# A change to a kernel

A Trainium2 kernel in raw Bass. Each change is traced through the code before it is run; then its result is given, and at the end why.

## The reference

~~~python
import numpy as np
import jax
import jax.numpy as jnp
def _softmax(x, axis=-1):
    return jax.nn.softmax(x, axis=axis)
def _gelu(x):
    return jax.nn.gelu(x, approximate=True)
def _silu(x):
    return jax.nn.silu(x)
def _sigmoid(x):
    return jax.nn.sigmoid(x)
def _layernorm(x, axis=-1, eps=1e-05):
    m = jnp.mean(x, axis=axis, keepdims=True)
    v = jnp.var(x, axis=axis, keepdims=True)
    return (x - m) / jnp.sqrt(v + eps)
def _scatter_add(tgt, idx, src, axis=0):
    return tgt.at[idx].add(src)
def _segment_sum(src, seg, n):
    return jax.ops.segment_sum(src, seg, n)
kernel_name = 'mk_vit_tower_d1_tok_img2048_r4_e84625'
def setup_inputs(seed: int=0):
    np.random.seed(seed)
    _w = jnp.asarray
    def _rec_inputs():
        import jax
        import jax.numpy as jnp
        _rk = jax.random.key(seed)
        x = -0.00178296 + 0.498989 * jax.random.normal(jax.random.fold_in(_rk, 1), (32, 256, 64, 2), jnp.float32)
        return x
    x = _rec_inputs()
    def _L0_tok_setup():
        import jax, jax.numpy as jnp
        import numpy as np
        H, N, CCH, LLEN = (256, 64, 1, 512)
        key = jax.random.key(seed)
        k1, k2 = jax.random.split(key, 2)
        log_dt = jax.random.uniform(k1, (H,), jnp.float32, float(np.log(0.001)), float(np.log(0.1)))
        C = 0.5 * jax.random.normal(k2, (CCH, H, N, 2), jnp.float32)
        log_w_real = jnp.full((H, N), float(np.log(0.5)), jnp.float32)
        w_imag = jnp.broadcast_to(np.pi * jnp.arange(N, dtype=jnp.float32), (H, N)) + jnp.zeros((H, N), jnp.float32)
        return {'C': C, 'log_dt': log_dt, 'log_w_real': log_w_real, 'w_imag': w_imag, 'L': LLEN}
    _L0_tok_all = _L0_tok_setup()
    _L0_tok_in = {k: v for k, v in _L0_tok_all.items() if k in ('log_dt', 'log_w_real', 'w_imag')}
    del _L0_tok_all
    def _L0_attn_setup():
        import jax, jax.numpy as jnp
        import numpy as np
        key = jax.random.key(seed)
        B, C, N = (8, 64, 512)
        x = jax.random.normal(key, (B, C, N), dtype=jnp.float32)
        return {'x': x}
    _L0_attn_all = _L0_attn_setup()
    _L0_attn_in = {k: v for k, v in _L0_attn_all.items() if k in ()}
    del _L0_attn_all
    def _L0_ffn_setup():
        import jax, jax.numpy as jnp
        import numpy as np
        B, S, D, E, FF, TOPK = (4, 512, 512, 8, 128, 2)
        key = jax.random.key(seed)
        k0, k1, k2, k3, k4 = jax.random.split(key, 5)
        x = jax.random.normal(k0, (B, S, D), dtype=jnp.float32)
        router_w = jax.random.normal(k1, (E, D), dtype=jnp.float32) * 0.02
        w1 = jax.random.normal(k2, (E, D, FF), dtype=jnp.float32) * 0.02
        w2 = jax.random.normal(k3, (E, FF, D), dtype=jnp.float32) * 0.02
        w3 = jax.random.normal(k4, (E, D, FF), dtype=jnp.float32) * 0.02
        return {'x': x, 'router_w': router_w, 'w1': w1, 'w2': w2, 'w3': w3}
    _L0_ffn_all = _L0_ffn_setup()
    _L0_ffn_in = {k: v for k, v in _L0_ffn_all.items() if k in ('router_w', 'w1', 'w2', 'w3')}
    del _L0_ffn_all
    return {'x': x, 'L0_tok_log_dt': _L0_tok_in['log_dt'], 'L0_tok_log_w_real': _L0_tok_in['log_w_real'], 'L0_tok_w_imag': _L0_tok_in['w_imag'], 'L0_ffn_router_w': _L0_ffn_in['router_w'], 'L0_ffn_w1': _L0_ffn_in['w1'], 'L0_ffn_w2': _L0_ffn_in['w2'], 'L0_ffn_w3': _L0_ffn_in['w3']}
def reference(x, L0_tok_log_dt, L0_tok_log_w_real, L0_tok_w_imag, L0_ffn_router_w, L0_ffn_w1, L0_ffn_w2, L0_ffn_w3):
    import jax
    import jax.numpy as jnp
    def _L0_tok_ref(C, log_dt, log_w_real, w_imag, L):
        import jax, jax.numpy as jnp
        import numpy as np
        H, N, CCH, LLEN = (256, 64, 1, 512)
        dt = jnp.exp(log_dt)
        Cc = C[..., 0] + 1j * C[..., 1]
        w = -jnp.exp(log_w_real) + 1j * w_imag
        dtA = w * dt[:, None]
        K = dtA[:, :, None] * jnp.arange(L)
        Cm = Cc * (jnp.exp(dtA) - 1.0) / w
        K = jnp.einsum('chn,hnl->chl', Cm, jnp.exp(K))
        return 2 * K.real
    def _L0_attn_ref(x):
        import jax, jax.numpy as jnp
        import numpy as np
        scores = jnp.einsum('bci,bcj->bij', x, x)
        weights = jax.nn.softmax(scores, axis=-1)
        context = jnp.einsum('bij,bcj->bci', weights, x)
        return context
    def _L0_ffn_ref(x, router_w, w1, w2, w3):
        import jax, jax.numpy as jnp
        import numpy as np
        B, S, D, E, FF, TOPK = (4, 512, 512, 8, 128, 2)
        bsz, seq, dim = x.shape
        num_experts = router_w.shape[0]
        x_flat = x.reshape(-1, dim)
        expert_scores = x_flat @ router_w.T
        top_scores, selected = jax.lax.top_k(expert_scores, TOPK)
        top_scores = jax.nn.softmax(top_scores.astype(jnp.float32), axis=-1).astype(x.dtype)
        flat_expert_idx = selected.reshape(-1)
        num_tokens_per_expert = jnp.bincount(flat_expert_idx, length=num_experts)
        sorted_indices = jnp.argsort(flat_expert_idx, stable=True)
        scatter_indices = sorted_indices // TOPK
        x_gathered = x_flat[scatter_indices]
        scores_sorted = top_scores.reshape(-1)[sorted_indices]
        xb = x_gathered.astype(jnp.bfloat16)
        gs = num_tokens_per_expert.astype(jnp.int32)
        w1b = w1.astype(jnp.bfloat16)
        w2b = w2.astype(jnp.bfloat16)
        w3b = w3.astype(jnp.bfloat16)
        x1 = jax.lax.ragged_dot(xb, w1b, gs)
        x3 = jax.lax.ragged_dot(xb, w3b, gs)
        h = jax.nn.silu(x1) * x3
        routed = jax.lax.ragged_dot(h, w2b, gs).astype(x.dtype)
        weighted = routed * scores_sorted[:, None]
        out_flat = jnp.zeros_like(x_flat).at[scatter_indices].add(weighted)
        return out_flat.reshape(bsz, seq, dim)
    h = _L0_tok_ref(x, L0_tok_log_dt, L0_tok_log_w_real, L0_tok_w_imag, 512)
    h = h + _L0_attn_ref(_layernorm(h, axis=-1))
    h = h + _L0_ffn_ref(_layernorm(h, axis=-1), L0_ffn_router_w, L0_ffn_w1, L0_ffn_w2, L0_ffn_w3)
    return h
_drawn_inputs = setup_inputs
def setup_inputs(seed=0):
    import zlib
    import numpy as np
    out = dict(_drawn_inputs(seed))
    spreads = {'L0_tok_log_w_real': (-0.6931471824645996, 0.2)}
    factors = {'L0_ffn_router_w': 3.686, 'L0_ffn_w1': 3.312, 'L0_ffn_w2': 3.242, 'L0_ffn_w3': 3.251}
    for name, (base, spread) in spreads.items():
        noise = np.random.default_rng([zlib.crc32(name.encode()), seed]).standard_normal(out[name].shape)
        drawn = base * np.exp(spread * noise) if base else spread * noise
        out[name] = jnp.asarray(drawn.astype(out[name].dtype))
    for name, factor in factors.items():
        out[name] = (out[name] * factor).astype(out[name].dtype)
    return out
~~~

## The kernel

This version passes the check below. Parts that the changes do not touch are left out, as marked.

~~~python
import math
import concourse.bass as bass
from concourse import mybir
from contextlib import ExitStack
F32 = mybir.dt.float32
BF16 = mybir.dt.bfloat16
F16 = mybir.dt.float16
I32 = mybir.dt.int32
U32 = mybir.dt.uint32
ALU = mybir.AluOpType
ACT = mybir.ActivationFunctionType
AX_X = mybir.AxisListType.X
P = 128
FINE = 128
FINE_LO = 16
EPS = 1e-5
DMA = 16
TURN = 6.2831850
HALF_TURN = 3.1415925
ROUND = 12582912.0
LOG2E = 1.0 / math.log(2.0)
TWO_PI = 2.0 * math.pi
LN2_PARTS = (0.693359375, math.log(2.0) - 0.693359375)
TWO_PI_PARTS = (6.28125, 1.9340515136718750e-3, TWO_PI - 6.28125 - 1.9340515136718750e-3)
# ... lines 25 to 27 left out
GROUP = 8
class Chain:
    def __init__(self, engine, semaphore, start=0):
        self.engine, self.semaphore, self.start, self.count = engine, semaphore, start, 0
    def step(self, instruction, held=None):
        self.count += 1
        instruction.then_inc(self.semaphore, 1)
        self.engine.wait_ge(self.semaphore, self.start + self.count)
        if held is not None:
            self.engine.sem_inc(held, 1)
def transpose(nc, out, in_, ident, start=True, stop=True):
    return nc.tensor.matmul(out, in_, ident, is_transpose=True, start=start, stop=stop, skip_group_check=True)
# ... lines 40 to 64 stand in the diff
            G = nc.gpsimd
            chain = Chain(pool, pool_chain)
# ... lines 67 to 73 stand in the diff
            rest = T["router_t"][:]
            for part in range(3):
                now = T["router_parts"][:, :, part, :]
# ... lines 77 to 87 stand in the diff
            step = Chain(dve, v_chain).step
            def horner(q, r):
                step(V.tensor_scalar(q, r, TAYLOR[0], None, ALU.mult))
# ... lines 91 to 131 stand in the diff
                step(V.scalar_tensor_tensor(out=e, in0=e, scalar=2.0, in1=e, op0=ALU.add, op1=ALU.mult))
            dve.wait_ge(sines_ready, 1)
            s, sh, er, ei = (T[n][:] for n in ("s", "sh", "er", "ei"))
            step(V.tensor_tensor(sh, sh, sh, ALU.mult))
# ... lines 136 to 142 stand in the diff
            step(V.reciprocal(d, d))
            step(V.tensor_tensor(gr, ei, wi, ALU.mult))
            step(V.tensor_tensor(t, er, decay, ALU.mult))
            step(V.tensor_tensor(gr, gr, t, ALU.subtract))
            step(V.tensor_tensor(gi, ei, decay, ALU.mult))
            step(V.tensor_tensor(t, er, wi, ALU.mult))
            step(V.tensor_tensor(gi, gi, t, ALU.add))
            lo, hi = slice(0, N), slice(N, P)
            vr, vi = T["vr"], T["vi"]
            step(V.scalar_tensor_tensor(out=vr[lo, :], in0=gr[lo, :], scalar=2.0, in1=d[lo, :], op0=ALU.mult, op1=ALU.mult))
# ... lines 153 to 242 stand in the diff
                for p in range(2):
                    group(2 * i + p, p, False)
# ... lines 245 to 343 stand in the diff
                for p in range(2):
                    group(2 * i + p, p, False)
# ... lines 346 to 353 stand in the diff
    A, F, G_BANK, O_BANK = PS[0:2], PS[2:6], PS[6], PS[7]
    turned16 = PS[6][:].bitcast(F16)
    turned_b = PS[6][:].bitcast(BF16)
    weights_here = sem("weights_here")
    h_here = sem("h_here")
    x_turned = sem("x_turned")
    moments_ready = sem("moments_ready")
    scale_ready = sem("scale_ready")
    norm_ready = sem("norm_ready")
# ... lines 363 to 405 left out
    def run(engine, step):
        def at(t):
# ... lines 408 to 415 left out
    with nc.Block() as block:
        @block.sync
        def _(sp):
            def step(t, u, v, a):
                if a is not None:
                    sp.wait_ge(x_turned, HC * a)
                    sp.dma_start(W["h"][:], T["h_t"][:, bass.ds(a, 1), :, :].rearrange("a o m h -> a (o m) h"))\
                        .then_inc(h_here, DMA)
                for b, c in ((v, 1), (u, 0)):
                    if b is not None:
                        sp.wait_ge(result_ready, HC * b + c + 1)
                        sp.dma_start(out[bass.ds(b, 1), c * P:(c + 1) * P, :].rearrange("o p l -> (o p) l"),
                                     row(b, c)).then_inc(stored, DMA)
            run(sp, step)
            sp.wait_ge(stored, DMA * HC * B)
        @block.gpsimd
        def _(pool):
            G = nc.gpsimd
            for e in range(E):
                for w, name in enumerate(("w1", "w3")):
                    pool.dma_start(W["up"][:, :, e // HALF, w, (e % HALF) * P:(e % HALF + 1) * P],
                                   D[name][e, :, :].rearrange("(k p) f -> p k f", p=P)).then_inc(weights_here, DMA)
            pool.dma_start(W["down"][:], D["w2"].rearrange("e f d -> f e d")).then_inc(weights_here, DMA)
            def step(t, u, v, a):
                def norm(b, n, c):
                    count = norms(b, n, c)
                    scale = W["scale"][:, n, c:c + 1]
                    pool.wait_ge(moments_ready, count)
                    pool.sem_inc(pool_held, 1)
                    G.tensor_scalar(scale, W["moments"][:, n, c, 1:2], EPS, None, ALU.add).then_inc(scale_ready, 1)
                    pool.wait_ge(scale_ready, 2 * count - 1)
                    G.tensor_tensor(scale, scale, T["minus_half"][:], ALU.pow).then_inc(scale_ready, 1)
                    pool.wait_ge(scale_ready, 2 * count)
                    pool.sem_inc(pool_held, 1)
                    G.tensor_scalar(W["shift"][:, n, c:c + 1], W["moments"][:, n, c, 0:1], -1.0, scale,
                                    ALU.mult, ALU.mult).then_inc(norm_ready, 1)
                if a is not None:
                    for c in range(HC):
                        norm(a, 0, c)
                    for c in range(HC):
                        pool.wait_ge(x_hi_ready, HC * a + c + 1)
                        G.tensor_tensor(W["x_lo"][:, c, :], W["whole"][:, c, :], W["x_hi"][:, c, :], ALU.subtract)\
                            .then_inc(x_lo_ready, 1)
                if t is not None:
                    for c in range(HC):
                        norm(t, 1, c)
                    for c in range(HC):
                        pool.wait_ge(y_hi_ready, HC * t + c + 1)
                        G.tensor_tensor(W["y_lo"][:, c, :], W["whole"][:, c, :], W["y_hi"][:, c, :], ALU.subtract)\
                            .then_inc(y_lo_ready, 1)
            run(pool, step)
        @block.tensor
        def _(pe):
            mm = nc.tensor.matmul
            ident, ident16, ident_b = T["ident"][:], T["ident16"][:], T["ident_b"][:]
            def step(t, u, v, a):
                def scores(i):
# ... lines 473 to 478 left out
                    rows = slice(i * P, (i + 1) * P)
                    bank = A[min(i, 1)][:]
                    for c in range(HC):
                        hi, lo = W["x_hi"][:, c, :], W["x_lo"][:, c, :]
                        mm(bank, hi[:, rows], hi, start=(c == 0), stop=False)
                        mm(bank, hi[:, rows], lo, start=False, stop=False)
                        last = mm(bank, lo[:, rows], hi, start=False, stop=(c == HC - 1))
                    last.then_inc(scores_ready, 1)
                def turn_probs(i):
# ... lines 488 to 490 left out
                    for j in range(LC):
                        last = transpose(nc, A[i // 3][:, j * P:(j + 1) * P], W["probs"][:, i, j * P:(j + 1) * P],
                                         ident, start=(j == 0), stop=(j == LC - 1))
                    last.then_inc(probs_turned, 1)
                def turn_h(c):
                    if c == 0:
                        pe.wait_ge(h_here, DMA * (a + 1))
                    if t is not None:
                        pe.wait_ge(p_lo_ready, LC * t + c + 3)
                    for m in range(M):
                        last = transpose(nc, A[c][:, m * P:(m + 1) * P], W["h"][:, m, c * P:(c + 1) * P], ident,
                                         start=(m == 0), stop=(m == M - 1))
                    last.then_inc(x_turned, 1)
                def context(c):
# ... lines 505 to 508 left out
                    for j in range(LC):
                        hi, lo = W["xt_hi"][:, c, j, :], W["xt_lo"][:, c, j, :]
                        mm(A[c][:], hi, W["p_hi"][:, j, :], start=(j == 0), stop=False)
                        mm(A[c][:], hi, W["p_lo"][:, j, :], start=False, stop=False)
                        last = mm(A[c][:], lo, W["p_hi"][:, j, :], start=False, stop=(j == LC - 1))
                    last.then_inc(context_ready, 1)
                def turn_x(part, n, ready, turned):
# ... lines 516 to 518 left out
                    bank = A[n][:].bitcast(F16)
                    for c in range(HC):
                        for j in range(LC):
                            at = (c * LC + j) * P
                            last = transpose(nc, bank[:, at:at + P], W[part][:, c, j * P:(j + 1) * P], ident16)
                    last.then_inc(turned, 1)
                def turn_y(c):
# ... lines 526 to 531 left out
                    for n, part in enumerate(("y_hi", "y_lo")):
                        for k in range(LC):
                            at = (n * LC + k) * P
                            last = transpose(nc, turned16[:, at:at + P], W[part][:, c, k * P:(k + 1) * P], ident16)
                    last.then_inc(y_turned, 1)
                def router(c):
# ... lines 538 to 541 left out
                    for n in range(2):
                        for k in range(LC):
                            last = mm(O_BANK[:, c * width:(c + 1) * width], W["yt"][:, c, n, k, :],
# ... lines 545 to 626 left out
        def _(act):
            S = nc.scalar
            def step(t, u, v, a):
# ... lines 630 to 647 left out
                def normalise(n, b, c, source, hi, ready):
                    act.wait_ge(norm_ready, norms(b, n, c))
                    for to in ("whole", hi):
                        last = S.activation(W[to][:, c, :], source, ACT.Identity, bias=W["shift"][:, n, c:c + 1],
                                            scale=W["scale"][:, n, c:c + 1])
# ... lines 653 to 661 left out
                if u is not None:
                    act.wait_ge(gap_ready, u + 1)
                    S.activation(W["gap_exp"][:], W["gap"][:], ACT.Exp).then_inc(gap_exp_ready, 1)
# ... lines 665 to 687 left out
                if a is not None:
                    act.wait_ge(x_lo_turned, a + 1)
                    S.activation(W["xt_lo"][:], A[1][:].bitcast(F16).rearrange("j (c k n) -> j c k n", c=HC, k=LC),
                                 ACT.Copy).then_inc(xt_lo_ready, 1)
# ... lines 692 to 695 left out
        def _(dve):
            V = nc.vector
            GATE_STEPS = 8
            def step(t, u, v, a):
                def moments(n, b, c, source):
                    V.bn_stats(W["stats"][:, c, :], source).then_inc(stats_ready, 1)
                    dve.wait_ge(stats_ready, norms(b, n, c))
                    dve.sem_inc(dve_held, 1)
# ... lines 704 to 714 left out
                def probs_lo(i):
                    dve.wait_ge(p_hi_ready, LC * t + i + 1)
                    cols = slice(i * P, (i + 1) * P)
                    V.tensor_tensor(W["p_lo"][:, :, cols], A[i // 3][:].rearrange("j (k i) -> j k i", k=LC),
                                    W["p_hi"][:, :, cols], ALU.subtract).then_inc(p_lo_ready, 1)
# ... lines 720 to 723 left out
                def top_two():
                    dve.wait_ge(router_ready, u + 1)
                    V.tensor_reduce(W["logits"][:], O_BANK[:, 0:HC * 3 * E].rearrange("n (c s e) -> n c e s", c=HC, s=3),
                                    AX_X, ALU.add).then_inc(router_read, 1)
                    dve.wait_ge(router_read, u + 1)
                    dve.sem_inc(dve_held, 1)
                    V.max(W["top"][:, 0, :], W["logits"][:, 0, :])
                    gates.step(V.max(W["top"][:, 1, :], W["logits"][:, 1, :]))
                    V.tensor_tensor(W["gap"][:], W["top"][:, :, 1], W["top"][:, :, 0], ALU.subtract).then_inc(gap_ready, 1)
# ... lines 733 to 735 left out
                def gate():
# ... lines 737 to 740 left out
                    for c in range(HC):
                        for k in range(2):
                            last = V.tensor_scalar(W["picked"][:, k, c, :], T["expert_ids"][:], W["index_f"][:, c, k:k + 1],
# ... lines 744 to 746 left out
                def hidden(c, half):
                    dve.wait_ge(silu_ready, 4 * u + 2 * c + half + 1)
                    for e in range(HALF):
                        last = V.scalar_tensor_tensor(
# ... lines 751 to 753 left out
                    last.then_inc(hidden_ready, 1)
# ... lines 755 to 758 left out
                def add_context(c):
                    dve.wait_ge(context_ready, HC * t + c + 1)
                    V.tensor_tensor(row(t, c), A[c][:], row(t, c), ALU.add).then_inc(h2_ready, 1)
                    dve.wait_ge(h2_ready, HC * t + c + 1)
                    dve.sem_inc(dve_held, 1)
                    moments(1, t, c, row(t, c))
                def result(b, c):
                    dve.wait_ge(down_ready, HC * b + c + 1)
                    V.tensor_tensor(row(b, c), O_BANK[:], row(b, c), ALU.add).then_inc(result_ready, 1)
# ... lines 768 to 821 left out
def build(nc, D, out):
    B, H, L = out.shape
    N = D["w_imag"].shape[0]
    E, LD, FF = D["w1"].shape
    M = L // FINE
    HC, LC = H // P, L // P
    assert 2 * N == P and FF == P and LD == L and M * B == P
    with ExitStack() as ctx:
        def sem(name):
            return ctx.enter_context(nc.semaphore(name))
        def tiles(stack, shapes):
            return {n: stack.enter_context(nc.sbuf_tensor(n, shape, dt)) for n, (shape, dt) in shapes.items()}
        T = tiles(ctx, {
            "h_t": ([P, B, M, H], F32),
            "router_t": ([P, LC, E], F32), "router_parts": ([P, LC, 3, E], BF16),
            "ident": ([P, P], F32), "ident_b": ([P, P], BF16), "ident16": ([P, P], F16),
            "expert_ids": ([P, E], F32), "minus_half": ([P, 1], F32),
# ... lines 839 to 868 stand in the diff
                "up": ([P, LC, 2, 2, E // 2 * FF], BF16), "down": ([P, E, L], BF16), "h": ([P, M, H], F32),
                "whole": ([P, HC, L], F32), "x_hi": ([P, HC, L], F16), "x_lo": ([P, HC, L], F16),
                "xt_hi": ([P, HC, LC, P], F16), "xt_lo": ([P, HC, LC, P], F16),
                "probs": ([P, LC, L], F32), "p_hi": ([P, LC, L], F16), "p_lo": ([P, LC, L], F16),
                "y_hi": ([P, HC, L], F16), "y_lo": ([P, HC, L], F16),
                "yt": ([P, HC, 2, LC, P], F16), "silu": ([P, 2, 512], F32),
                "hidden": ([P, HC, E, FF], BF16), "hidden_t": ([P, HC, E, P], BF16),
                "stats": ([P, HC, 6], F32), "moments": ([P, 2, HC, 2], F32), "scale": ([P, 2, HC], F32),
# ... lines 877 to 883 left out
            tower(nc, D, T, W, PS, sem, out)
_OUT = (32, 256, 512)
def kernel(**inputs):
# ... lines 887 to 901 left out
    D = {n: nc.dram_tensor(f"in_{n}", a.shape, _mybir.dt.from_np(a.dtype), kind="ExternalInput").ap()
# ... lines 903 to 907 left out
~~~

## The check

Each version is built for the chip and then run in the instruction-level simulator with its race detector on. The run must end, and the outputs must be finite and agree with the reference within bounds. A version can fail by a data race, a semaphore race, a deadlock, NaN or inf, wrong values, a read of memory that it has not written, or a refusal by the build. The simulator fills memory that was never written with NaN and refuses most reads of bytes that still belong to an earlier tile.

## Change 1, to the kernel above

~~~diff
--- before.py
+++ after.py
@@ -40,25 +40,35 @@
 def build_tables(nc, D, T, sem):
     H = D["log_dt"].shape[0]
     N = D["w_imag"].shape[0]
-    M = T["coef_a"].shape[1]
+    M = T["coarse_a"].shape[1] + 1
+    POWERS = [a0 for a0 in range(FINE_LO)] + [FINE_LO * a1 for a1 in range(FINE // FINE_LO)] \
+        + [FINE * m for m in range(1, M)]
+    HI0 = FINE_LO
+    CO0 = HI0 + FINE // FINE_LO
+    ALL = len(POWERS)
     inputs_here = sem("inputs_here")
     consts_set = sem("consts_set")
     pool_chain = sem("pool_chain")
     v_chain = sem("v_chain")
+    turns_known = sem("turns_known")
     re_ready = sem("re_ready")
     angle_ready = sem("angle_ready")
-    coarse_angle_ready = sem("coarse_angle_ready")
+    decay_ready = sem("decay_ready")
+    lo_turns = sem("lo_turns")
+    hi_turns = sem("hi_turns")
     sines_ready = sem("sines_ready")
-    exps_ready = sem("exps_ready")
+    waves_ready = sem("waves_ready")
+    abs_ready = sem("abs_ready")
+    hi_scaled = sem("hi_scaled")
     with nc.Block() as block:
         @block.sync
         def _(sp):
+            sp.dma_start(T["logs"][:, 0:H],
+                         D["log_dt"].rearrange("(a h) -> a h", a=1).to_broadcast([P, H])).then_inc(inputs_here, DMA)
             for half in range(2):
                 rows = slice(half * N, (half + 1) * N)
                 sp.dma_start(T["w_imag"][rows, :], D["w_imag"][:, :]).then_inc(inputs_here, DMA)
-                sp.dma_start(T["logs"][rows, H:2 * H], D["log_w_real"][:, :]).then_inc(inputs_here, DMA)
-            sp.dma_start(T["logs"][:, 0:H],
-                         D["log_dt"].rearrange("(a h) -> a h", a=1).to_broadcast([P, H])).then_inc(inputs_here, DMA)
+                sp.dma_start(T["decay"][rows, :], D["log_w_real"][:, :]).then_inc(inputs_here, DMA)
             sp.dma_start(T["router_t"][:], D["router_t"].rearrange("(k p) e -> p k e", p=P)).then_inc(inputs_here, DMA)
         @block.gpsimd
         def _(pool):
@@ -67,7 +77,7 @@
             chain.step(G.memset(T["ident"][:], 0.0))
             chain.step(G.affine_select(out=T["ident"][:], in_=T["ident"][:], compare_op=ALU.not_equal, fill=1.0,
                                        base=0, pattern=[[-1, P]], channel_multiplier=1))
-            chain.step(G.iota(T["fine_int"][:], pattern=[[1, FINE]], base=0, channel_multiplier=0))
+            chain.step(G.iota(T["ids_int"][:], pattern=[[1, T["expert_ids"].shape[1]]], base=0, channel_multiplier=0))
             G.tensor_copy(T["ident_b"][:], T["ident"][:]).then_inc(consts_set, 1)
             G.tensor_copy(T["ident16"][:], T["ident"][:]).then_inc(consts_set, 1)
             pool.wait_ge(inputs_here, 6 * DMA)
@@ -77,11 +87,30 @@
                 chain.step(G.tensor_copy(now, rest))
                 if part < 2:
                     chain.step(G.tensor_tensor(rest, rest, now, ALU.subtract))
-            G.tensor_copy(T["fine"][:], T["fine_int"][:]).then_inc(consts_set, 1)
-            G.tensor_copy(T["expert_ids"][:], T["fine_int"][:, 0:T["expert_ids"].shape[1]]).then_inc(consts_set, 1)
-            chain.step(G.memset(T["minus_half"][:], -0.5))
-            chain.step(G.memset(T["quarter"][0:N, :], 0.25))
-            G.memset(T["quarter"][N:P, :], 0.0).then_inc(consts_set, 1)
+            G.tensor_copy(T["expert_ids"][:], T["ids_int"][:]).then_inc(consts_set, 1)
+            G.memset(T["minus_half"][:], -0.5).then_inc(consts_set, 1)
+            G.memset(T["quarter"][:], 0.5 * HALF_TURN).then_inc(consts_set, 1)
+            pool.wait_ge(turns_known, 1)
+            hi = slice(HI0, ALL)
+            for i in range(HI0, ALL):
+                G.tensor_scalar(T["frac"][:, i, :], T["turns"][:], float(POWERS[i]), None, ALU.mult)
+                last = G.tensor_scalar(T["whole"][:, i, :], T["turns"][:], float(POWERS[i]), ROUND, ALU.mult, ALU.add)
+            chain.step(last)
+            chain.step(G.tensor_scalar(T["whole"][:, hi, :], T["whole"][:, hi, :], ROUND, None, ALU.subtract))
+            G.tensor_tensor(T["frac"][:, hi, :], T["frac"][:, hi, :], T["whole"][:, hi, :], ALU.subtract)\
+                .then_inc(hi_turns, 1)
+            pool.wait_ge(waves_ready, 1)
+            hi = slice(HI0, CO0)
+            G.tensor_tensor(T["cosine"][:, hi, :], T["cosine"][:, hi, :], T["size"][:, hi, :], ALU.mult)
+            G.tensor_tensor(T["frac"][:, hi, :], T["frac"][:, hi, :], T["size"][:, hi, :], ALU.mult).then_inc(hi_scaled, 1)
+            co = slice(CO0, ALL)
+            G.tensor_tensor(T["coarse_a"][:], T["cosine"][:, co, :], T["size"][:, co, :], ALU.mult)
+            G.tensor_tensor(T["coarse_b"][:], T["frac"][:, co, :], T["size"][:, co, :], ALU.mult).then_inc(consts_set, 1)
+            pool.wait_ge(consts_set, 6)
+            G.tensor_scalar(T["coarse_b"][0:N, :, :], T["coarse_b"][0:N, :, :], -1.0, None, ALU.mult)
+            pool.wait_ge(waves_ready, 2)
+            G.tensor_tensor(T["lo_cos"][:], T["cosine"][:, 0:FINE_LO, :], T["size"][:, 0:FINE_LO, :], ALU.mult)\
+                .then_inc(consts_set, 1)
         @block.vector
         def _(dve):
             V = nc.vector
@@ -91,41 +120,39 @@
                 for c in TAYLOR[1:]:
                     step(V.scalar_tensor_tensor(out=q, in0=q, scalar=c, in1=r, op0=ALU.add, op1=ALU.mult))
             dve.wait_ge(inputs_here, 6 * DMA)
-            x, k, r, q, ki = (T[n][:] for n in ("logs", "k", "r", "q", "ki"))
+            x, k, r, dt, ki = (T[n][:] for n in ("logs", "k", "r", "dt", "ki"))
             step(V.tensor_scalar(k, x, LOG2E, ROUND, ALU.mult, ALU.add))
             step(V.tensor_scalar(k, k, ROUND, -126.0, ALU.subtract, ALU.max))
             step(V.tensor_scalar(k, k, 127.0, None, ALU.min))
             step(V.scalar_tensor_tensor(out=r, in0=k, scalar=-LN2_PARTS[0], in1=x, op0=ALU.mult, op1=ALU.add))
             step(V.scalar_tensor_tensor(out=r, in0=k, scalar=-LN2_PARTS[1], in1=r, op0=ALU.mult, op1=ALU.add))
-            horner(q, r)
+            horner(dt, r)
             step(V.tensor_scalar(ki, k, 127.0, None, ALU.add))
             step(V.tensor_scalar(ki, ki, 23, None, ALU.logical_shift_left))
-            step(V.scalar_tensor_tensor(out=q, in0=q, scalar=1.0, in1=ki.bitcast(F32), op0=ALU.add, op1=ALU.mult))
-            dt, decay = T["q"][:, 0:H], T["q"][:, H:2 * H]
-            re, im, wi = T["re"][:], T["im"][:], T["w_imag"][:]
-            V.tensor_tensor(im, wi, dt, ALU.mult)
+            step(V.scalar_tensor_tensor(out=dt, in0=dt, scalar=1.0, in1=ki.bitcast(F32), op0=ALU.add, op1=ALU.mult))
+            re, im, wi, decay, rad, turns = (T[n][:] for n in ("re", "im", "w_imag", "decay", "rad", "turns"))
+            step(V.tensor_tensor(im, wi, dt, ALU.mult))
+            step(V.tensor_scalar(k, im, 1.0 / TWO_PI, ROUND, ALU.mult, ALU.add))
+            step(V.tensor_scalar(k, k, ROUND, None, ALU.subtract))
+            step(V.scalar_tensor_tensor(out=rad, in0=k, scalar=-TWO_PI_PARTS[0], in1=im, op0=ALU.mult, op1=ALU.add))
+            for part in TWO_PI_PARTS[1:]:
+                step(V.scalar_tensor_tensor(out=rad, in0=k, scalar=-part, in1=rad, op0=ALU.mult, op1=ALU.add))
+            step(V.tensor_scalar(turns, rad, 1.0 / TWO_PI, None, ALU.mult))
+            V.sem_inc(turns_known, 1)
+            dve.wait_ge(decay_ready, 1)
             step(V.scalar_tensor_tensor(out=re, in0=decay, scalar=-1.0, in1=dt, op0=ALU.mult, op1=ALU.mult))
             V.sem_inc(re_ready, 1)
-            ka, rad, turns = T["k"][:, 0:H], T["rad"][:], T["turns"][:]
-            step(V.tensor_scalar(ka, im, 1.0 / TWO_PI, ROUND, ALU.mult, ALU.add))
-            step(V.tensor_scalar(ka, ka, ROUND, None, ALU.subtract))
-            step(V.scalar_tensor_tensor(out=rad, in0=ka, scalar=-TWO_PI_PARTS[0], in1=im, op0=ALU.mult, op1=ALU.add))
-            for part in TWO_PI_PARTS[1:]:
-                step(V.scalar_tensor_tensor(out=rad, in0=ka, scalar=-part, in1=rad, op0=ALU.mult, op1=ALU.add))
-            step(V.tensor_scalar(turns, rad, 1.0 / TWO_PI, None, ALU.mult))
             step(V.tensor_scalar(rad, rad, HALF_TURN, -HALF_TURN, ALU.min, ALU.max))
             V.sem_inc(angle_ready, 1)
-            cu, ct, csin, ccos = (T[n][:] for n in ("cu", "ct", "csin", "ccos"))
-            for m in range(M):
-                last = V.tensor_scalar(cu[:, m, :], turns, float(FINE * m), None, ALU.mult)
+            for i in range(HI0):
+                last = V.tensor_scalar(T["whole"][:, i, :], turns, float(POWERS[i]), ROUND, ALU.mult, ALU.add)
             step(last)
-            step(V.tensor_scalar(ct, cu, ROUND, None, ALU.add))
-            step(V.scalar_tensor_tensor(out=csin, in0=ct, scalar=ROUND, in1=cu, op0=ALU.subtract, op1=ALU.subtract))
-            step(V.tensor_scalar(cu, csin, -1.0, 0.25, ALU.mult, ALU.add))
-            step(V.tensor_scalar(ct, cu, ROUND, None, ALU.add))
-            step(V.scalar_tensor_tensor(out=ccos, in0=ct, scalar=ROUND, in1=cu, op0=ALU.subtract, op1=ALU.subtract))
-            V.sem_inc(coarse_angle_ready, 1)
-            y, e = T["k"][:, H:2 * H], T["e"][:]
+            step(V.tensor_scalar(T["whole"][:, 0:HI0, :], T["whole"][:, 0:HI0, :], ROUND, None, ALU.subtract))
+            for i in range(HI0):
+                last = V.scalar_tensor_tensor(out=T["frac"][:, i, :], in0=turns, scalar=float(POWERS[i]),
+                                              in1=T["whole"][:, i, :], op0=ALU.mult, op1=ALU.subtract)
+            last.then_inc(lo_turns, 1)
+            y, e = T["y"][:], T["e"][:]
             step(V.tensor_scalar(y, re, EXPM1_LOW, 0.5 ** HALVINGS, ALU.max, ALU.mult))
             horner(e, y)
             for _ in range(HALVINGS):
@@ -136,7 +163,7 @@
             step(V.scalar_tensor_tensor(out=er, in0=e, scalar=1.0, in1=sh, op0=ALU.add, op1=ALU.mult))
             step(V.scalar_tensor_tensor(out=er, in0=er, scalar=-2.0, in1=e, op0=ALU.mult, op1=ALU.add))
             step(V.scalar_tensor_tensor(out=ei, in0=e, scalar=1.0, in1=s, op0=ALU.add, op1=ALU.mult))
-            d, t, gr, gi = T["rad"][:], T["r"][:, 0:H], T["gr"][:], T["gi"][:]
+            d, t, gr, gi = (T[n][:] for n in ("d", "t", "gr", "gi"))
             step(V.tensor_tensor(d, decay, decay, ALU.mult))
             step(V.tensor_tensor(t, wi, wi, ALU.mult))
             step(V.tensor_tensor(d, d, t, ALU.add))
@@ -153,90 +180,96 @@
             step(V.scalar_tensor_tensor(out=vi[lo, :], in0=gi[lo, :], scalar=-2.0, in1=d[lo, :], op0=ALU.mult, op1=ALU.mult))
             step(V.scalar_tensor_tensor(out=vr[hi, :], in0=gi[hi, :], scalar=2.0, in1=d[hi, :], op0=ALU.mult, op1=ALU.mult))
             step(V.scalar_tensor_tensor(out=vi[hi, :], in0=gr[hi, :], scalar=2.0, in1=d[hi, :], op0=ALU.mult, op1=ALU.mult))
-            dve.wait_ge(exps_ready, M + 1)
-            a, b, u = T["coef_a"][:], T["coef_b"][:], T["cu"][:]
-            mag = T["exp_coarse"][:]
-            vrb = vr[:].unsqueeze(1).to_broadcast([P, M, H])
-            vib = vi[:].unsqueeze(1).to_broadcast([P, M, H])
-            step(V.tensor_tensor(ccos, ccos, mag, ALU.mult))
-            step(V.tensor_tensor(csin, csin, mag, ALU.mult))
-            step(V.tensor_tensor(a, ccos, vrb, ALU.mult))
-            step(V.tensor_tensor(u, csin, vib, ALU.mult))
+            dve.wait_ge(waves_ready, 2)
+            step(V.tensor_tensor(T["lo_sin"][:], T["frac"][:, 0:HI0, :], T["size"][:, 0:HI0, :], ALU.mult))
+            dve.wait_ge(hi_scaled, 1)
+            a, b, u = T["hi_a"][:], T["hi_b"][:], T["whole"][:, HI0:CO0, :]
+            co, si = T["cosine"][:, HI0:CO0, :], T["frac"][:, HI0:CO0, :]
+            vrb = vr[:].unsqueeze(1).to_broadcast([P, CO0 - HI0, H])
+            vib = vi[:].unsqueeze(1).to_broadcast([P, CO0 - HI0, H])
+            step(V.tensor_tensor(a, co, vrb, ALU.mult))
+            step(V.tensor_tensor(u, si, vib, ALU.mult))
             step(V.tensor_tensor(a, a, u, ALU.subtract))
-            step(V.tensor_tensor(b, ccos, vib, ALU.mult))
-            step(V.tensor_tensor(u, csin, vrb, ALU.mult))
+            step(V.tensor_tensor(b, co, vib, ALU.mult))
+            step(V.tensor_tensor(u, si, vrb, ALU.mult))
             step(V.scalar_tensor_tensor(out=b, in0=b, scalar=-1.0, in1=u, op0=ALU.mult, op1=ALU.subtract))
         @block.scalar
         def _(act):
             S = nc.scalar
+            act.wait_ge(inputs_here, 6 * DMA)
+            S.activation(T["decay"][:], T["decay"][:], ACT.Exp).then_inc(decay_ready, 1)
             act.wait_ge(re_ready, 1)
-            re = T["re"][:]
-            for a0 in range(FINE_LO):
-                S.activation(T["exp_lo"][:, a0, :], re, ACT.Exp, scale=float(a0))
-            for a1 in range(FINE // FINE_LO):
-                S.activation(T["exp_hi"][:, a1, :], re, ACT.Exp, scale=float(FINE_LO * a1))
-            for m in range(M):
-                S.activation(T["exp_coarse"][:, m, :], re, ACT.Exp, scale=float(FINE * m)).then_inc(exps_ready, 1)
+            for i in range(ALL):
+                S.activation(T["size"][:, i, :], T["re"][:], ACT.Exp, scale=float(POWERS[i]))
             act.wait_ge(angle_ready, 1)
             S.activation(T["s"][:], T["rad"][:], ACT.Sin)
             S.activation(T["sh"][:], T["rad"][:], ACT.Sin, scale=0.5).then_inc(sines_ready, 1)
-            act.wait_ge(coarse_angle_ready, 1)
-            S.activation(T["csin"][:], T["csin"][:], ACT.Sin, scale=-TURN)
-            S.activation(T["ccos"][:], T["ccos"][:], ACT.Sin, scale=-TURN).then_inc(exps_ready, 1)
+            act.wait_ge(consts_set, 5)
+            for n, (turns, part) in enumerate(((hi_turns, slice(HI0, ALL)), (lo_turns, slice(0, HI0)))):
+                act.wait_ge(turns, 1)
+                S.activation(T["cosine"][:, part, :], T["frac"][:, part, :], ACT.Abs).then_inc(abs_ready, 1)
+                act.wait_ge(abs_ready, n + 1)
+                S.activation(T["frac"][:, part, :], T["frac"][:, part, :], ACT.Sin, scale=TURN)
+                S.activation(T["cosine"][:, part, :], T["cosine"][:, part, :], ACT.Sin, scale=-TURN,
+                             bias=T["quarter"][:, 0:1]).then_inc(waves_ready, 1)
 def mix_tokens(nc, D, T, W, PS, sem):
     H = D["log_dt"].shape[0]
     N = D["w_imag"].shape[0]
-    M = T["coef_a"].shape[1]
+    M = T["coarse_a"].shape[1] + 1
     B = D["c"].shape[3]
     GROUPS = H // GROUP
+    HALF = GROUP // 2
     A1 = FINE // FINE_LO
     c_here = [sem(f"c_here{p}") for p in range(2)]
-    turns_ready = sem("turns_ready")
-    phase_ready = sem("phase_ready")
-    frac_ready = sem("frac_ready")
-    wave_ready = sem("wave_ready")
-    mag_ready = sem("mag_ready")
-    part_ready = sem("part_ready")
+    q_part_ready = sem("q_part_ready")
+    p_part_ready = sem("p_part_ready")
+    q_first = sem("q_first")
+    p_first = sem("p_first")
     q_ready = sem("q_ready")
     p_ready = sem("p_ready")
     products_ready = sem("products_ready")
     products_stored = sem("products_stored")
-    v_chain = sem("mix_v_chain")
     def c_count(g, p):
-        return (g - p) * DMA + 2 * DMA
+        return (g - p) * 2 * DMA + 4 * DMA
+    def fine(table, q):
+        return T[table][:, :, bass.ds(q * HALF, HALF)].rearrange("p a h -> p h a")
+    def low(table, q):
+        return fine(table, q).unsqueeze(2).to_broadcast([P, HALF, A1, FINE_LO])
+    def high(table, q):
+        return fine(table, q).unsqueeze(3).to_broadcast([P, HALF, A1, FINE_LO])
+    def coarse(table, g):
+        return T[table][:, :, bass.ds(g * GROUP, GROUP)].unsqueeze(3).to_broadcast([P, M - 1, GROUP, B])
+    def over_steps(c):
+        return c.unsqueeze(1).to_broadcast([P, M - 1, GROUP, B])
     with nc.Block() as block:
         @block.sync
         def _(sp):
             def load(g, p):
                 for half in range(2):
-                    sp.dma_start(W["c"][p][half * N:(half + 1) * N, :, :, :],
-                                 D["c"][:, :, bass.ds(g * GROUP, GROUP), :].rearrange("r n h b -> n r h b"))\
-                        .then_inc(c_here[p], DMA)
+                    rows = slice(half * N, (half + 1) * N)
+                    for to, part in ((W["p"][p][rows, 0, :, :], half), (W["swapped"][p][rows, :, :], 1 - half)):
+                        sp.dma_start(to, D["c"][part, :, bass.ds(g * GROUP, GROUP), :]).then_inc(c_here[p], DMA)
             load(0, 0)
             load(1, 1)
             with sp.Fori(1, GROUPS // 2) as i:
                 for p in range(2):
-                    sp.wait_ge(p_ready, 2 * i + p - 1)
+                    sp.wait_ge(products_ready, 2 * (2 * i + p - 1))
                     load(2 * i + p, p)
         @block.gpsimd
         def _(pool):
             G = nc.gpsimd
             def group(g, p, first):
-                h = bass.ds(g * GROUP, GROUP)
-                if not first:
-                    pool.wait_ge(q_ready, g - 1)
-                G.tensor_tensor(
-                    W["mag"][p][:],
-                    T["exp_hi"][:, :, h].rearrange("p a h -> p h a").unsqueeze(3).to_broadcast([P, GROUP, A1, FINE_LO]),
-                    T["exp_lo"][:, :, h].rearrange("p a h -> p h a").unsqueeze(2).to_broadcast([P, GROUP, A1, FINE_LO]),
-                    ALU.mult).then_inc(mag_ready, 1)
+                for s in range(2):
+                    q = 2 * g + s
+                    if not first or p:
+                        pool.wait_ge(q_ready, q - 1)
+                    G.tensor_tensor(W["q_part"][s][:], high("hi_b", q), low("lo_sin", q), ALU.mult)\
+                        .then_inc(q_part_ready, 1)
                 pool.wait_ge(c_here[p], c_count(g, p))
                 if not first:
                     pool.wait_ge(p_ready, g - 1)
-                G.tensor_tensor(
-                    W["part"][p][:],
-                    T["coef_b"][:, :, h].rearrange("p m h -> p h m").unsqueeze(3).to_broadcast([P, GROUP, M, B]),
-                    W["c"][p][:, 1, :, :].unsqueeze(2).to_broadcast([P, GROUP, M, B]), ALU.mult).then_inc(part_ready, 1)
+                G.tensor_tensor(W["p_part"][p][:], coarse("coarse_b", g), over_steps(W["swapped"][p][:]), ALU.mult)\
+                    .then_inc(p_part_ready, 1)
             group(0, 0, True)
             group(1, 1, True)
             with pool.Fori(1, GROUPS // 2) as i:
@@ -245,99 +278,53 @@
         @block.scalar
         def _(act):
             S = nc.scalar
-            def phase(g, p):
-                act.wait_ge(turns_ready, g + 1)
-                S.activation(W["turns"][p][:], W["turns"][p][:], ACT.Identity, bias=T["quarter"][:, 0:1])\
-                    .then_inc(phase_ready, 1)
-            def wave(g, p):
-                act.wait_ge(frac_ready, g + 1)
-                S.activation(W["q"][p][:], W["q"][p][:], ACT.Sin, scale=-TURN).then_inc(wave_ready, 1)
-            def store(g, p):
-                act.wait_ge(products_ready, g + 1)
-                for bank in range(2):
-                    last = S.activation(
-                        T["h_t"][:, :, :, bass.ds(g * GROUP + 4 * bank, 4)].rearrange("a b m h -> a h m b"),
-                        PS[2 * p + bank][:].rearrange("a (h m b) -> a h m b", h=4, m=M), ACT.Copy)
-                last.then_inc(products_stored, 1)
-            phase(0, 0)
-            phase(1, 1)
-            wave(0, 0)
-            with act.Fori(0, GROUPS // 2 - 1) as i:
-                for p in range(2):
-                    phase(2 * i + p + 2, p)
-                    wave(2 * i + p + 1, 1 - p)
-                    store(2 * i + p, p)
-            wave(GROUPS - 1, 1)
-            store(GROUPS - 2, 0)
-            store(GROUPS - 1, 1)
+            with act.Fori(0, GROUPS // 2) as i:
+                for n in range(4):
+                    q = 4 * i + n
+                    act.wait_ge(products_ready, q + 1)
+                    S.activation(T["h_t"][:, :, :, bass.ds(q * HALF, HALF)].rearrange("a b m h -> a h m b"),
+                                 PS[n][:].rearrange("a (h m b) -> a h m b", h=HALF, m=M), ACT.Copy)\
+                        .then_inc(products_stored, 1)
         @block.vector
         def _(dve):
             V = nc.vector
-            def turns(g, p):
-                V.tensor_tensor(
-                    W["turns"][p][:],
-                    T["turns"][:, bass.ds(g * GROUP, GROUP)].unsqueeze(2).to_broadcast([P, GROUP, FINE]),
-                    T["fine"][:].unsqueeze(1).to_broadcast([P, GROUP, FINE]), ALU.mult).then_inc(turns_ready, 1)
-            def fractions(g, p, first):
-                dve.wait_ge(phase_ready, g + 1)
-                if not first:
-                    dve.wait_ge(products_ready, g - 1)
-                V.tensor_scalar(W["q"][p][:], W["turns"][p][:], ROUND, None, ALU.add).then_inc(v_chain, 1)
-                dve.wait_ge(v_chain, 3 * g + 1)
-                V.scalar_tensor_tensor(out=W["q"][p][:], in0=W["q"][p][:], scalar=ROUND, in1=W["turns"][p][:],
-                                       op0=ALU.subtract, op1=ALU.subtract).then_inc(v_chain, 1)
-                dve.wait_ge(v_chain, 3 * g + 2)
-                V.sem_inc(frac_ready, 1)
-            def p_table(g, p, first):
-                h = bass.ds(g * GROUP, GROUP)
+            def group(g, p, first):
+                for s in range(2):
+                    q = 2 * g + s
+                    if not first or p:
+                        dve.wait_ge(products_ready, q - 1)
+                    V.tensor_tensor(W["q"][s][:], high("hi_a", q), low("lo_cos", q), ALU.mult).then_inc(q_first, 1)
                 dve.wait_ge(c_here[p], c_count(g, p))
-                if not first:
-                    dve.wait_ge(products_ready, g - 1)
-                V.tensor_tensor(
-                    W["p"][p][:],
-                    T["coef_a"][:, :, h].rearrange("p m h -> p h m").unsqueeze(3).to_broadcast([P, GROUP, M, B]),
-                    W["c"][p][:, 0, :, :].unsqueeze(2).to_broadcast([P, GROUP, M, B]), ALU.mult).then_inc(v_chain, 1)
-                dve.wait_ge(v_chain, 3 * g + 3)
-                dve.wait_ge(part_ready, g + 1)
-                V.tensor_tensor(W["p"][p][:], W["p"][p][:], W["part"][p][:], ALU.add).then_inc(p_ready, 1)
-            def q_table(g, p):
-                dve.wait_ge(wave_ready, g + 1)
-                dve.wait_ge(mag_ready, g + 1)
-                V.tensor_tensor(W["q"][p][:], W["q"][p][:], W["mag"][p][:].rearrange("p h a b -> p h (a b)"),
-                                ALU.mult).then_inc(q_ready, 1)
-            turns(0, 0)
-            turns(1, 1)
-            fractions(0, 0, True)
-            p_table(0, 0, True)
-            turns(2, 0)
-            fractions(1, 1, True)
-            q_table(0, 0)
-            p_table(1, 1, True)
-            with dve.Fori(1, GROUPS // 2 - 1) as i:
+                V.tensor_tensor(W["p"][p][:, 1:M, :, :], coarse("coarse_a", g), over_steps(W["p"][p][:, 0, :, :]), ALU.mult)\
+                    .then_inc(p_first, 1)
+                dve.wait_ge(p_part_ready, g + 1)
+                dve.wait_ge(p_first, g + 1)
+                V.tensor_tensor(W["p"][p][:, 1:M, :, :], W["p"][p][:, 1:M, :, :], W["p_part"][p][:], ALU.add)\
+                    .then_inc(p_ready, 1)
+                for s in range(2):
+                    q = 2 * g + s
+                    dve.wait_ge(q_part_ready, q + 1)
+                    dve.wait_ge(q_first, q + 1)
+                    V.tensor_tensor(W["q"][s][:], W["q"][s][:], W["q_part"][s][:], ALU.add).then_inc(q_ready, 1)
+            group(0, 0, True)
+            group(1, 1, True)
+            with dve.Fori(1, GROUPS // 2) as i:
                 for p in range(2):
-                    turns(2 * i + p + 1, 1 - p)
-                    fractions(2 * i + p, p, False)
-                    q_table(2 * i + p - 1, 1 - p)
-                    p_table(2 * i + p, p, False)
-            turns(GROUPS - 1, 1)
-            fractions(GROUPS - 2, 0, False)
-            q_table(GROUPS - 3, 1)
-            p_table(GROUPS - 2, 0, False)
-            fractions(GROUPS - 1, 1, False)
-            q_table(GROUPS - 2, 0)
-            p_table(GROUPS - 1, 1, False)
-            q_table(GROUPS - 1, 1)
+                    group(2 * i + p, p, False)
         @block.tensor
         def _(pe):
             def group(g, p, first):
-                pe.wait_ge(q_ready, g + 1)
                 pe.wait_ge(p_ready, g + 1)
-                if not first:
-                    pe.wait_ge(products_stored, g - 1)
-                for h in range(GROUP):
-                    last = nc.tensor.matmul(PS[2 * p + h // 4][:, (h % 4) * P:(h % 4 + 1) * P], W["q"][p][:, h, :],
-                                            W["p"][p][:, h, :, :].rearrange("p m b -> p (m b)"), start=True, stop=True)
-                last.then_inc(products_ready, 1)
+                for s in range(2):
+                    q = 2 * g + s
+                    pe.wait_ge(q_ready, q + 1)
+                    if not first:
+                        pe.wait_ge(products_stored, q - 3)
+                    for h in range(HALF):
+                        last = nc.tensor.matmul(PS[2 * p + s][:, h * P:(h + 1) * P],
+                                                W["q"][s][:, h, :, :].rearrange("p a1 a0 -> p (a1 a0)"),
+                                                W["p"][p][:, :, s * HALF + h, :], start=True, stop=True)
+                    last.then_inc(products_ready, 1)
             group(0, 0, True)
             group(1, 1, True)
             with pe.Fori(1, GROUPS // 2) as i:
@@ -346,8 +333,8 @@
 def tower(nc, D, T, W, PS, sem, out):
     B = D["c"].shape[3]
     E = D["w1"].shape[0]
-    M = T["coef_a"].shape[1]
-    L = M * FINE
+    L = D["w1"].shape[1]
+    M = L // FINE
     HC = D["log_dt"].shape[0] // P
     LC = L // P
     HALF = E // 2
@@ -839,30 +826,32 @@
         })
         PS = [ctx.enter_context(nc.psum_tensor(f"bank{i}", [P, 512], F32)) for i in range(8)]
         with ExitStack() as token_stack:
+            HI = FINE // FINE_LO
             T.update(tiles(token_stack, {
-                "exp_lo": ([P, FINE_LO, H], F32), "exp_hi": ([P, FINE // FINE_LO, H], F32), "turns": ([P, H], F32),
-                "fine": ([P, FINE], F32), "quarter": ([P, 1], F32),
-                "coef_a": ([P, M, H], F32), "coef_b": ([P, M, H], F32),
+                "lo_cos": ([P, FINE_LO, H], F32), "lo_sin": ([P, FINE_LO, H], F32),
+                "hi_a": ([P, HI, H], F32), "hi_b": ([P, HI, H], F32),
+                "coarse_a": ([P, M - 1, H], F32), "coarse_b": ([P, M - 1, H], F32), "quarter": ([P, 1], F32),
             }))
             flat = T["h_t"][:].rearrange("a b m h -> a (b m h)")
             at = 0
-            scratch = {"logs": 2 * H, "k": 2 * H, "r": 2 * H, "q": 2 * H, "ki": 2 * H, "w_imag": H, "re": H, "im": H,
-                       "rad": H, "e": H, "s": H, "sh": H, "er": H, "ei": H, "gr": H, "gi": H, "vr": H, "vi": H}
             S = dict(T)
-            for n, size in scratch.items():
-                S[n] = flat[:, at:at + size]
-                at += size
-            for n in ("cu", "ct", "csin", "ccos", "exp_coarse"):
-                S[n] = flat[:, at:at + M * H].rearrange("p (m h) -> p m h", m=M)
-                at += M * H
+            for n in ("logs", "k", "r", "dt", "ki", "w_imag", "decay", "re", "im", "rad", "turns", "y", "e", "s", "sh",
+                      "er", "ei", "d", "t", "gr", "gi", "vr", "vi"):
+                S[n] = flat[:, at:at + H]
+                at += H
+            powers = FINE_LO + HI + M - 1
+            for n in ("whole", "frac", "size"):
+                S[n] = flat[:, at:at + powers * H].rearrange("p (a h) -> p a h", a=powers)
+                at += powers * H
+            S["cosine"] = S["whole"]
             S["ki"] = S["ki"].bitcast(I32)
-            S["fine_int"] = flat[:, at:at + FINE].bitcast(I32)
+            S["ids_int"] = flat[:, at:at + E].bitcast(I32)
             build_tables(nc, D, S, sem)
             with ExitStack() as work_stack:
                 W = {n: [work_stack.enter_context(nc.sbuf_tensor(f"{n}_{p}", shape, F32)) for p in range(2)]
-                     for n, shape in (("turns", [P, GROUP, FINE]), ("q", [P, GROUP, FINE]),
-                                      ("mag", [P, GROUP, FINE // FINE_LO, FINE_LO]), ("p", [P, GROUP, M, B]),
-                                      ("part", [P, GROUP, M, B]), ("c", [P, 2, GROUP, B]))}
+                     for n, shape in (("q", [P, GROUP // 2, HI, FINE_LO]), ("q_part", [P, GROUP // 2, HI, FINE_LO]),
+                                      ("p", [P, M, GROUP, B]), ("p_part", [P, M - 1, GROUP, B]),
+                                      ("swapped", [P, GROUP, B]))}
                 mix_tokens(nc, D, T, W, PS, sem)
         with ExitStack() as tower_stack:
             W = tiles(tower_stack, {
~~~

### Trace

1. Hunks in order.
   - `build_tables` head: M from `coarse_a`, the list `POWERS`, new semaphores.
   - sync: `logs` narrows to H columns, `log_w_real` goes to `decay`.
   - gpsimd: `ids_int` replaces `fine_int`; hi/coarse turns, scaling, `coarse_a/b` and `lo_cos` added.
   - vector: `turns_known`, `decay_ready`, low turns added; later `lo_sin`, `hi_a`, `hi_b`.
   - scalar: Exp of `decay`, all `size` powers, Abs from `frac` into `cosine`, Sin in place.
   - `mix_tokens`: q from hi×lo tables, p from c times coarse, new semaphores, half-group products.
   - `tower`: L from `w1`.
   - `build`: new tables, scratch map, `S["cosine"] = S["whole"]`, W shapes.

2. Sizes. H=256, M=4, B=32, N=64, E=8. `POWERS` has 16+8+3=27 entries; HI0=16, CO0=24, ALL=27. Scratch names number 23, so 23·256=5888 elements; three tables of 27·256=6912 give 20736; the sum 26624 plus 8 for `ids_int` lies within `h_t`'s 32768.

3. SBUF total in bytes, because it is tight. `h_t` 131072; router_t 128, router_parts 192, ident 512, ident_b 256, ident16 256, expert_ids 32, minus_half 4: 132452. Token tables: lo 2·16384, hi 2·8192, coarse 2·3072, quarter 4: 55300. W: 2·(2048+2048+4096+3072+1024)=24576. Total 212328. The Trainium skill's SBUF page gives 224 KiB less a 16 KiB descriptor scratch, about 208 KiB, so about 500 bytes remain. The earlier version used 211816. It fits, barring unseen tiles larger than that.

4. Inputs. Six DMAs: logs, w_imag twice, decay twice, router. `wait_ge(inputs_here, 6 * DMA)` matches on the vector, gpsimd and scalar queues. `S.activation(T["decay"][:], ...)` rewrites decay in place, then `decay_ready`; the vector queue waits for it before `re`. Closed.

5. `consts_set` counts: ident_b 1, ident16 2, expert_ids 3, minus_half 4, quarter 5, coarse_b 6, lo_cos 7. All come from the gpsimd queue. `act.wait_ge(consts_set, 5)` therefore covers quarter, and `pool.wait_ge(consts_set, 6)` covers the product into `coarse_b` before its sign change.

6. Deadlock in the tables? gpsimd needs `turns_known`, which the vector queue raises after only inputs. Scalar needs `re_ready`, `angle_ready`, then `hi_turns` (gpsimd), then `lo_turns`. The vector queue raises `lo_turns` before `dve.wait_ge(sines_ready, 1)`, and scalar raises `sines_ready` before any turns wait. gpsimd waits for `waves_ready` 1, which needs only `hi_turns`. No cycle.

7. Hi turns: for i=16, `frac` and `whole` are written from `turns`; the same for i=26; `chain.step(last)` waits; ROUND is subtracted; `frac` minus `whole`, then `hi_turns`. Abs then writes `cosine[16:27]`, the same bytes as `whole[16:27]`, after the last read of `whole` by gpsimd. Sin waits for `abs_ready` before overwriting `frac`. Angles: |frac| ≤ 0.5, Sin of TURN·frac; cosine is Sin(π/2 − TURN·|frac|), within ±π/2. Legal and correct so far. Low turns follow the same shape on the vector queue, with `abs_ready` 2.

8. Hi scaling: after `waves_ready` 1, gpsimd multiplies `cosine[16:24]` and `frac[16:24]` by `size`, raising `hi_scaled`. `size` was written earlier on the scalar queue than the waves. The vector queue waits for `hi_scaled` before reading. Order holds.

9. The vector queue then sets `a, b, u = T["hi_a"][:], T["hi_b"][:], T["whole"][:, HI0:CO0, :]` and `co, si = T["cosine"][:, HI0:CO0, :], T["frac"][:, HI0:CO0, :]`. Does `u` hold anything live? `S["cosine"] = S["whole"]` makes `u` and `co` the same bytes, slices 16 to 23. By hand:
   - `a = co * vr`: right.
   - `u = si * vi`: overwrites `co` with si·vi.
   - `a = a - u`: right, co·vr − si·vi.
   - `b = co * vib`: reads the overwritten bytes, giving si·vi·vi instead of co·vi.
   - `u = si * vr`, `b = -b - u`: gives −si·vi² − si·vr instead of −co·vi − si·vr.
   
   Every step is awaited on the vector queue, so this is no race; it is a deterministic clobber. Nothing rewrites cosine between.

10. Is the error large? For a1=0, si=0 and co=1, so hi_b should be −vi but becomes 0. In the low half vi against vr goes as the tangent of half the angle dt·πn, which reaches many radians, so there vi is commonly as large as vr. `q = hi_a·lo_cos + hi_b·lo_sin` loses that term for every a0>0. The error reaches the token mix at full relative size, then attention and routing. Values stay finite: all factors are bounded.

11. Do the other formulas stand? Row 0 of p is c itself (real in the low half, imaginary in the high), `swapped` the other part; `coarse_b` is negated in the low half, so p = Re(c·E) and Im(c·E). q should be Re(vE) and −Im(vE). The algebra is right apart from `hi_b`.

12. Mix semaphores. `c_count(0,0)`=64, four DMAs; `c_count(2,0)`=128. Load of g=2 waits products 2·1=2, both halves of group 0; the last, g=31, waits 60, group 29. q buffers: q=2 waits products 1; q=4 waits 3; q=63 waits 62. `q_part` waits `q_ready` q−1, `p_part` waits `p_ready` g−1. Banks: group 2, s=0 is q=4, waits `products_stored` 1, bank 0 stored. Scalar reads `PS[n]`, n=q mod 4, equal to 2p+s. Group 1 on the vector queue waits only for products of group 0, whose inputs are complete. No deadlock or reuse race.

13. Operand shapes: q operands are [P,4,8,16], p operands [P,3,8,32]; the moving operand `W["p"][p][:, :, s * HALF + h, :]` has 4·32=128 columns against 128 output columns. gpsimd touches only SBUF. No rule on the skill pages is broken; the Trainium skill does not state how the builder compares a two-dimensional output with such an operand.

14. Weighing. The certain fault is `u` over `co` in step 9, present on every schedule, ordered and finite. Space and the moving operand's shape are lesser risks of a refusal. The forecast is that the run should end with finite but wrong outputs.

Verdict before the run: it gives wrong values (chance of passing: 3 in 100).

### Result

The version gave wrong values.

~~~text
output 0 (32, 256, 512): relative error 7.456e-01 (under 2e-2 is asked for); farthest at (4, 252, 1): -6.972684860229492 for 11.94489574432373
~~~

## Trying a fix

Step 9 found it: relative error 7.456e-01, finite, farthest at (4, 252, 1), fits `u` overwriting `co` before `hi_b` is formed. `u` needs other bytes; `size[16:24]` has its shape, and its last readers precede `hi_scaled`. No other printed product has this slip.

~~~diff
--- before.py
+++ after.py
@@ -184,5 +184,5 @@
             step(V.tensor_tensor(T["lo_sin"][:], T["frac"][:, 0:HI0, :], T["size"][:, 0:HI0, :], ALU.mult))
             dve.wait_ge(hi_scaled, 1)
-            a, b, u = T["hi_a"][:], T["hi_b"][:], T["whole"][:, HI0:CO0, :]
+            a, b, u = T["hi_a"][:], T["hi_b"][:], T["size"][:, HI0:CO0, :]
             co, si = T["cosine"][:, HI0:CO0, :], T["frac"][:, HI0:CO0, :]
             vrb = vr[:].unsqueeze(1).to_broadcast([P, CO0 - HI0, H])
~~~

`co` now survives until `b` has read it, so `hi_b` becomes −co·vi − si·vr. The vector queue writes `size[16:24]` only after `waves_ready` 2 and `hi_scaled`, while gpsimd may still read only `size[24:27]` and `size[0:16]`, which are disjoint. Space and semaphore counts are unchanged. The remaining risk is a second numerical fault hidden by the first, such as a sign in the new tables; the recounted algebra shows none. Chance of passing: 92 in 100.

The patched version passed the check.

The pass confirms that `u` over `co` was the only fault the check could see; the patched version was not run on a chip. The patch cures the fault, adds no wait and gives up nothing of the change. A slice of `flat` after `ids_int` would also do: 2048 elements past 26632 stay within 32768. Bytes of its own for all of `cosine` would not fit, since 6912 more exceed it.

## Why change 1 failed

A temporary may take the bytes of a scratch name only when its write is ordered after the last read, under any name that shares them, of the values that they hold. Here `S["cosine"] = S["whole"]` extends the use of those rows to the product `b = co·vib`. The earlier kernel was protected because its `u` was `cu`, with bytes apart from `ccos` and `csin`.

A chip would be harmed too (not run): the code itself orders the overwrite before the read.

The trace in hindsight. The forecast was right. Step 9 decided it, by following `u` and `co` through the alias to `b = co * vib`. Step 10's loss for the first high power also recounts correctly.

Step 12 is false in "waits only for products of group 0": group 1 on the vector queue also waits for `c_here[1]` at 64, `p_part_ready` at 2, `q_part_ready` at 3 and 4, and its own `p_first` and `q_first`. No deadlock follows from them. Step 6 is likewise too narrow in "which needs only `hi_turns`": on the scalar queue `waves_ready` 1 also stands behind the inputs, `re_ready`, `angle_ready`, `consts_set` at 5 and `abs_ready` at 1, none of which waits for `waves_ready`, so there is still no cycle.

The space sum of 212328 and the scratch sum of 26624 recount. The first result settles the doubts of steps 3 and 13: the build accepted the space and the moving operand. The pass of the patched version bears out steps 11 and 12 in finding no second fault in the algebra or the mix semaphores.

To carry over. When scratch names are made to share bytes, as in `S["cosine"] = S["whole"]`, check every later temporary taken under one name against operands still to be read under the other, through the last read of each.
